# A change to a kernel

A Trainium2 kernel in Tile for eight cores. Each change is traced through the code before it is run; then its result is given, and at the end why.

## The inputs

From the reference program:

~~~python
kernel_name = 'mk_perceiver_d1_seqx_r4_db39cf'
~~~

The reference program's inputs, by name, type and shape, before any split over the cores:

~~~text
x: bfloat16 [1, 256, 1024]
ctx_4096: bfloat16 [1, 4096, 1024]
L0_xattn_Wq: bfloat16 [1024, 4096]
L0_xattn_Wk: bfloat16 [1024, 512]
L0_xattn_Wv: bfloat16 [1024, 512]
L0_xattn_Wo: bfloat16 [4096, 1024]
L0_attn_qkv_w: bfloat16 [12288, 1024]
L0_attn_out_w: bfloat16 [1024, 4096]
L0_attn_gate_w: bfloat16 [4096, 1024]
L0_attn_norm_w: bfloat16 [4096]
L0_ffn_A: bfloat16 [4, 16, 1024]
L0_ffn_B: bfloat16 [4, 1024, 16]
L0_ffn_Wr: bfloat16 [4, 1024]
~~~

## The kernel

This version passes the check below.

~~~python
import math
import numpy as np
import ml_dtypes
import concourse.bass as bass
from concourse import mybir
BF = mybir.dt.bfloat16
F32 = mybir.dt.float32
ACT = mybir.ActivationFunctionType
ALU = mybir.AluOpType
CORES = ("core_a", "core_b", "hbm")
def input_shard_spec():
    return {
        "ctx_4096": (None, CORES, None),
        "L0_xattn_Wq": (None, CORES),
        "L0_xattn_Wo": (CORES, None),
        "L0_attn_qkv_w": (CORES, None),
        "L0_attn_out_w": (None, CORES),
        "L0_attn_gate_w": (CORES, None),
        "L0_attn_norm_w": (CORES,),
    }
def _decay_table():
    H = 32
    base = 1.0 / 2.0 ** (8.0 / H)
    factor = 1.0 - 1 / (32 - 1 + 1e-05) + 1e-05
    slope = base ** (np.arange(H) + 1.0) * factor
    f = np.arange(256)
    diff = f[None, :] - np.arange(128)[:, None]
    d = 0.125 * np.where(diff >= 0, np.exp(-slope[:, None, None] * np.maximum(diff, 0)), 0.0)
    d = d.reshape(8, 4, 128, 2, 128).transpose(0, 2, 3, 1, 4).reshape(8, 128, 1024)
    return np.ascontiguousarray(d).astype(ml_dtypes.bfloat16)
def kernel(tc, ins, outs):
    nc = tc.nc
    x = ins["x"][0]
    ctx = ins["ctx_4096"][0]
    Wq, Wk, Wv, Wo = (ins["L0_xattn_" + n] for n in ("Wq", "Wk", "Wv", "Wo"))
    qkv_w, out_w, gate_w, norm_w = (ins["L0_attn_" + n] for n in ("qkv_w", "out_w", "gate_w", "norm_w"))
    A, B, Wr = (ins["L0_ffn_" + n] for n in ("A", "B", "Wr"))
    out = outs[0][0]
    cbf = np.zeros((128, 256), np.float32)
    cbf[:, :128] = np.eye(128)
    cbf[:, 128:] = 1.0
    cst_bf = nc.inline_tensor(cbf.astype(ml_dtypes.bfloat16), name="cst_bf")
    a = np.arange(128)
    cst_m = nc.inline_tensor(((a[:, None] % 16 == a[None, :] % 16) * 0.125).astype(np.float32), name="cst_m")
    cst_d = nc.inline_tensor(_decay_table(), name="cst_d")
    from contextlib import ExitStack
    with ExitStack() as es:
        E = es.enter_context
        pool = E(tc.sbuf_pool(name="main", bufs=1))
        pp = E(tc.sbuf_pool(name="pt", bufs=8))
        sm = E(tc.sbuf_pool(name="small", bufs=1))
        phase = ExitStack()
        bank = [phase.enter_context(tc.psum_pool(name="pa", bufs=8))]
        def T(name, shape, dt=BF, p=None, tag=None):
            return (p or pool).tile(shape, dt, name=name, tag=tag or name)
        def PT():
            return bank[0].tile([128, 1024], BF, name="t", tag="t")
        def PF():
            return bank[0].tile([128, 512], F32, name="t", tag="t")
        E(tc.manual_schedule(engines={mybir.EngineType.PE, mybir.EngineType.Activation, mybir.EngineType.DVE, mybir.EngineType.Pool}))
        pid = nc.gpsimd.partition_id()
        cb = T("cb", [128, 256])
        xs = T("xs", [128, 2, 1024], tag="xs")
        cx = T("cx", [128, 4, 1024])
        wk = T("wk", [128, 8, 512])
        wv = T("wv", [128, 8, 512])
        wkg = T("wkg", [128, 8, 128])
        wvg = T("wvg", [128, 8, 128])
        wq = T("wq", [128, 8, 512])
        wo = T("wo", [128, 4, 1024])
        X = [None if j in (0, 1, 3, 4) else T("X%d" % j, [128, 64, 32]) for j in range(8)]
        ow = T("ow", [128, 8, 512])
        nw = T("nw", [128, 4])
        dt_ = T("dt", [128, 2, 4, 128])
        mm = T("mm", [128, 128], F32)
        aw = T("aw", [72, 1024])
        bnat = T("bnat", [128, 8, 64])
        xown = [T("xown%d" % t, [128, 128]) for t in range(2)]
        cr = ctx.rearrange("(p k) c -> p k c", k=4)
        wkr = Wk.rearrange("(k p) n -> p k n", p=128)
        wvr = Wv.rearrange("(k p) n -> p k n", p=128)
        nc.sync.dma_start(out=cx[:, 0, :], in_=cr[:, 0, :])
        nc.scalar.dma_start(out=cb[:], in_=cst_bf[:, :])
        nc.sync.dma_start(out=cx[:, 1, :], in_=cr[:, 1, :])
        nc.scalar.dma_start(out=cx[:, 2, :], in_=cr[:, 2, :])
        nc.sync.dma_start(out=cx[:, 3, :], in_=cr[:, 3, :])
        for i in range(4):
            (nc.scalar, nc.sync)[i % 2].dma_start(out=wk[:, 2 * i : 2 * i + 2, :], in_=wkr[:, 2 * i : 2 * i + 2, :])
        nc.sync.dma_start(out=xs[:], in_=x.rearrange("(t p) c -> p t c", t=2))
        for i in range(2):
            nc.sync.dma_start(out=wv[:, 4 * i : 4 * i + 4, :], in_=wvr[:, 4 * i : 4 * i + 4, :])
        nc.sync.dma_start(out=wq[:], in_=Wq.rearrange("(k p) n -> p k n", p=128))
        warm = sm.tile([128, 1], F32, name="warm")
        nc.vector.memset(warm[:], 0.0)
        wz = T("wz", [128, 512], tag="oS")
        nc.vector.memset(wz[:], 0.0)
        f = PF()
        for _ in range(6):
            nc.tensor.matmul(f[:], lhsT=wz[:, 0:128], rhs=wz[:], start=True, stop=True)
        nc.scalar.activation(out=warm[:], in_=warm[:], func=ACT.Exp)
        g = pid // 2
        gs = nc.gpsimd.snap(g * 128)
        nc.gpsimd.tensor_copy(out=wkg[:], in_=wk[:, :, bass.ds(gs, 128)])
        JS = (2, 0, 1, 3, 4, 5, 6, 7)
        SYNC = mybir.DependencyInfo(mybir.DependencyClass.Sync, mybir.DependencyReason.DATA)
        def late(o, i, after, eng=nc.sync):
            d = eng.dma_start(out=o, in_=i)
            tc.add_manual_dep(d.ins, after.ins.name, SYNC, reason="bulk loads behind the exchanges of K and V")
        def load_x(j, after):
            for J in range(4):
                c = 128 * j + 32 * J
                late(X[j][32 * J : 32 * J + 32, 0:48, :], qkv_w[:, c : c + 32].rearrange("(B a) e -> a B e", a=32), after)
        def loads_after_k(after):
            late(wo[:], Wo.rearrange("(h p) n -> p h n", p=128), after)
            load_x(2, after)
        def loads_after_v(after):
            pid_sp = nc.sync.partition_id()
            late(aw[0:64, :], A.rearrange("e r c -> (e r) c"), after)
            late(aw[64:68, :], Wr[:, :], after)
            late(aw[68:72, :], Wr[:, :], after)
            for j in JS[1:]:
                load_x(j, after)
            for t in range(2):
                late(xown[t][:], x[bass.ds(pid_sp * 16 + 128 * t, 16), :].rearrange("p (j n) -> j p n", j=8), after)
            late(mm[:], cst_m[:, :], after)
            for j in JS:
                for J in range(4):
                    c = 128 * j + 32 * J
                    late(X[j][32 * J : 32 * J + 32, 48:64, :], gate_w[:, c : c + 32].rearrange("(B a) e -> a B e", a=32), after)
            with nc.allow_non_contiguous_dma(reason="512 gains"):
                late(nw[:], norm_w.rearrange("(h p) -> p h", p=128), after)
            late(dt_[:].rearrange("p k h f -> p (k h f)"), cst_d[bass.ds(pid_sp, 1), :, :].rearrange("o p f -> p (o f)"), after)
            owr = out_w.rearrange("(k p) n -> p k n", p=128)
            for k in range(4):
                late(ow[:, 2 * k : 2 * k + 2, :], owr[:, 2 * k : 2 * k + 2, :], after)
            for e in range(4):
                late(bnat[:, :, e * 16 : e * 16 + 16], B[e].rearrange("(k p) r -> p k r", p=128), after)
            for h in range(4):
                for J in range(4):
                    c = 128 * h + 32 * J
                    late(Xo[32 * J : 32 * J + 32, h], out_w[:, c : c + 32].rearrange("(B a) e -> a B e", a=32), after)
        ident = cb[:, 0:128]
        ones = cb[:, 128:256]
        mhalf = T("mhalf", [128, 1], F32, sm)
        nc.gpsimd.memset(mhalf[:], -0.5)
        kb = T("kb", [128, 8, 512])
        vb = T("vb", [128, 8, 4, 128])
        kr = T("kr", [128, 8, 512])
        vr = T("vr", [128, 8, 512])
        pair = lambda name, shape, dt=BF, tag=None: [T("%s%d" % (name, t), shape, dt, tag=tag and "%s%d" % (tag, t)) for t in range(2)]
        y1 = pair("y1_", [128, 8, 128], tag="y")
        y1r = pair("y1r", [128, 8, 128])
        ho = pair("ho", [128, 8, 16])
        hT = pair("hT", [128, 8, 8, 16])
        y2 = pair("y2_", [128, 8, 128], tag="y")
        y2r = pair("y2r", [128, 8, 128])
        ss = pair("ss", [128, 8], F32)
        ssr = pair("ssr", [128, 8], F32)
        ex = pair("ex", [128, 72], F32)
        exr = pair("exr", [16, 8, 72], F32)
        fo = pair("fo", [128, 128])
        far = [T("far%d" % k, [128, 8 if k == 0 else 4, 128]) for k in range(3)]
        cc = E(
            tc.collective(
                replica_groups=[list(range(8))],
                shared_outs=[kr[:], vr[:]] + [b[t][:] for b in (y1r, hT, y2r, ssr, exr) for t in range(2)] + [f[:] for f in far],
                sems=15,
            )
        )
        def xchg(k, dst, src, **kw):
            inc = cc.remote_dma_broadcast_einops(dst, src, remote_sem=cc.sems[k], **kw)
            cc.wait_inc(cc.sems[k], inc, acquire=[dst])
        def ln_stats(src, n):
            st = sm.tile([128, 2, 6], F32, name="st%d" % n)
            mv = sm.tile([128, 2], F32, name="mv%d" % n)
            rs = sm.tile([128, 1], F32, name="rs%d" % n)
            for h in range(2):
                nc.vector.bn_stats(out=st[:, h, :], in_=src[:, h * 512 : h * 512 + 512])
            nc.vector.bn_aggr(out=mv[:], in_=st[:].rearrange("p a b -> p (a b)"))
            nc.vector.tensor_scalar(out=rs[:], in0=mv[:, 1:2], scalar1=1e-5, scalar2=None, op0=ALU.add)
            nc.gpsimd.tensor_tensor(out=rs[:], in0=rs[:], in1=mhalf[:], op=ALU.pow)
            return mv, rs
        def ln_apply(src, dst, mv, rs):
            nc.vector.tensor_scalar(out=dst, in0=src, scalar1=mv[:, 0:1], scalar2=rs[:], op0=ALU.subtract, op1=ALU.mult)
        xn = T("xn", [128, 2, 1024], tag="xn")
        xT = T("xT", [128, 8, 2, 128], tag="xT")
        cT = T("cT", [128, 8, 4, 128], tag="cT")
        for k in range(4):
            tp = PT()
            for j in range(8):
                nc.tensor.transpose(tp[:, j * 128 : j * 128 + 128], cx[:, k, j * 128 : j * 128 + 128], ident)
            (nc.scalar.copy if k % 2 else nc.vector.tensor_copy)(out=cT[:, :, k, :], in_=tp[:].rearrange("p (j n) -> p j n", j=8))
        ln = [ln_stats(xs[:, t, :], t) for t in range(2)]
        nc.gpsimd.tensor_copy(out=wvg[:], in_=wv[:, :, bass.ds(gs, 128)])
        ks = [PF() for _ in range(4)]
        def k_mm(gi, j):
            nc.tensor.matmul(ks[gi][:], lhsT=wk[:, j, gi * 128 : gi * 128 + 128], rhs=cT[:, j].rearrange("p k n -> p (k n)"), start=j == 0, stop=j == 7)
        for j in range(4):
            for gi in range(4):
                k_mm(gi, j)
        for gi in range(4):
            for j in range(4, 8):
                k_mm(gi, j)
            nc.vector.tensor_copy(out=kb[:, 2 * gi, :], in_=ks[gi][:])
            nc.scalar.copy(out=kb[:, 2 * gi + 1, :], in_=ks[gi][:])
        xchg(0, kr[:], kb[:], rearrange="R p S f -> S p R f")
        loads_after_k(cc.last_trigger)
        for t in range(2):
            ln_apply(xs[:, t, :], xn[:, t, :], *ln[t])
        vb2 = vb[:].rearrange("p (g u) k d -> p g u k d", u=2)
        def v_rows(k):
            f = PF()
            for j in range(8):
                nc.tensor.matmul(f[:], lhsT=cT[:, j, k, :], rhs=wv[:, j, :], start=j == 0, stop=j == 7)
            fv = f[:].rearrange("p (g d) -> p g d", g=4)
            nc.vector.tensor_copy(out=vb2[:, :, 0, k, :], in_=fv)
            nc.scalar.copy(out=vb2[:, :, 1, k, :], in_=fv)
        for k in range(3):
            v_rows(k)
        for t in range(2):
            tp = PT()
            for j in range(8):
                nc.tensor.transpose(tp[:, j * 128 : j * 128 + 128], xn[:, t, j * 128 : j * 128 + 128], ident)
            (nc.scalar.copy if t % 2 else nc.vector.tensor_copy)(out=xT[:, :, t, :], in_=tp[:].rearrange("p (j n) -> p j n", j=8))
        v_rows(3)
        xchg(1, vr[:], vb[:].rearrange("p s k d -> p s (k d)"), rearrange="R p S f -> S p R f")
        Xo = T("Xo", [128, 4, 32, 32], tag="kb")
        X01 = T("X01", [128, 2, 64, 32], tag="vb")
        X[0:2] = [X01[:, j] for j in range(2)]
        X34 = T("X34", [128, 2, 64, 32], tag="wq")
        X[3:5] = [X34[:, j] for j in range(2)]
        v_sent = cc.last_trigger
        loads_after_v(v_sent)
        qT = T("qT", [128, 2, 4, 128])
        for u in range(2):
            f = PF()
            for h in range(2):
                for j in range(8):
                    nc.tensor.matmul(f[:, h * 256 : h * 256 + 256], lhsT=wq[:, j, (2 * u + h) * 128 : (2 * u + h) * 128 + 128], rhs=xT[:, j].rearrange("p t n -> p (t n)"), start=j == 0, stop=j == 7)
            (nc.scalar.copy, nc.vector.tensor_copy)[u](out=qT[:, :, 2 * u : 2 * u + 2, :].rearrange("p t h n -> p h t n"), in_=f[:].rearrange("p (h t n) -> p h t n", h=2, t=2))
        kl = T("kl", [128, 256])
        vl = T("vl", [128, 256])
        f = PF()
        for j in range(8):
            nc.tensor.matmul(f[:, 0:256], lhsT=wkg[:, j, :], rhs=xT[:, j].rearrange("p t n -> p (t n)"), start=j == 0, stop=j == 7)
        nc.vector.tensor_copy(out=kl[:], in_=f[:, 0:256])
        f = PF()
        for t in range(2):
            for j in range(8):
                nc.tensor.matmul(f[:, t * 128 : t * 128 + 128], lhsT=xT[:, j, t, :], rhs=wvg[:, j, :], start=j == 0, stop=j == 7)
        nc.vector.tensor_copy(out=vl[:], in_=f[:, 0:256])
        ktiles = [(kl, kl[:, t * 128 : t * 128 + 128], vl[:, t * 128 : t * 128 + 128]) for t in range(2)]
        for k in range(4):
            for r in range(8):
                ktiles.append((kr, kr[:, r, k * 128 : k * 128 + 128], vr[:, r, k * 128 : k * 128 + 128]))
        NK = len(ktiles)
        scale = 1.0 / math.sqrt(128.0)
        phase.close()
        phase = ExitStack()
        po = E(tc.psum_pool(name="po", bufs=1, side="right", reuse_waits="tile"))
        bank[0] = E(tc.psum_pool(name="pm", bufs=1, side="right", reuse_waits="tile"))
        ps = phase.enter_context(tc.psum_pool(name="ps", bufs=3, reuse_waits="tile"))
        o = [PF(), po.tile([128, 512], F32, name="o1")]
        pts = []
        acc = pair("acc", [128, 3, 1024])
        NP = NK // 2
        GROUPS = ((nc.vector, (0, 3, 4, 6, 7)), (nc.vector, (9, 10, 12, 13, 15)), (nc.gpsimd, (1, 2, 5, 8, 11, 14)))
        def scores(n):
            t, i = divmod(n, NP)
            s = ps.tile([128, 1024], F32, name="s", tag="s")
            for u in range(2):
                nc.tensor.matmul(s[:, u * 512 : u * 512 + 512], lhsT=ktiles[2 * i + u][1], rhs=qT[:, t].rearrange("p h n -> p (h n)"), start=True, stop=True)
            p = pp.tile([128, 1024], BF, name="p", tag="p")
            nc.scalar.activation(out=p[:], in_=s[:], func=ACT.Exp, scale=scale)
            pts.append(p)
        def sums(n):
            t, i = divmod(n, NP)
            for k, (eng, members) in enumerate(GROUPS):
                if i in members[1:]:
                    first = i == members[1]
                    eng.tensor_add(out=acc[t][:, k, :], in0=pts[t * NP + members[0]][:] if first else acc[t][:, k, :], in1=pts[n][:])
        def av(n):
            t, i = divmod(n, NP)
            for u in range(2):
                nc.tensor.matmul(o[t][:], lhsT=ktiles[2 * i + u][2], rhs=pts[n][:, u * 512 : u * 512 + 512], start=i == 0 and u == 0, stop=i == NP - 1 and u == 1)
        wT = [T("wT%d" % k, [128, 2, 2048], tag=g) for k, g in enumerate(("cx", "cT", "wk", "wv"))]
        def w_cols(j, n0, n1):
            return wT[j // 2][:, j % 2, n0:n1]
        TRANSPOSES = [(j, k) for j in JS for k in range(3)] + [(j, 3) for j in JS] + [(8 + h, k) for h in range(4) for k in range(2)]
        nblk = 0
        def blocks(n):
            nonlocal nblk
            for j, k in TRANSPOSES[nblk : nblk + n]:
                if j < 8:
                    src, dst = X[j][:, 16 * k : 16 * k + 16, :], w_cols(j, 512 * k, 512 * k + 512)
                else:
                    src, dst = Xo[:, j - 8, 16 * k : 16 * k + 16, :], owT[:, j - 8, 512 * k : 512 * k + 512]
                nc.vector.transpose(dst, src.rearrange("p b e -> p (b e)"))
            nblk += n
        ENG = (mybir.EngineType.PE, mybir.EngineType.Activation, mybir.EngineType.DVE, mybir.EngineType.Pool, mybir.EngineType.SP)
        def in_range(sums, n):
            ok = sm.tile([128, 4], F32, name="ok%d" % n)
            okb = sm.tile([128, 1], BF, name="okb%d" % n)
            nc.vector.tensor_scalar(out=ok[:], in0=sums, scalar1=1e-18, scalar2=None, op0=ALU.is_ge)
            nc.vector.scalar_tensor_tensor(out=ok[:], in0=sums, scalar=1e18, in1=ok[:], op0=ALU.is_le, op1=ALU.mult)
            nc.vector.tensor_reduce(out=okb[:], in_=ok[:], axis=mybir.AxisListType.X, op=ALU.min)
            return okb
        def exact(q, dst):
            mx = pp.tile([128, 1024], BF, name="p", tag="p")[:, 0:512]
            sd = T("sd", [128, 3, 512], F32, tag="acc0")
            mb = T("mb", [128, 512], F32, tag="xs")
            mq8 = sm.tile([128, 4], BF, name="mq8", tag="mq8")
            def each(body):
                for t in range(2):
                    body(kl[:, t * 128 : t * 128 + 128], vl[:, t * 128 : t * 128 + 128])
                with tc.For_i(0, 4096, 128) as i:
                    body(kr[:].rearrange("p r f -> p (r f)")[:, bass.ds(i, 128)], vr[:].rearrange("p r f -> p (r f)")[:, bass.ds(i, 128)])
            def score(kap):
                f = PF()
                nc.tensor.matmul(f[:], lhsT=kap, rhs=q, start=True, stop=True)
                return f
            def pass_max(kap, vap):
                nc.vector.tensor_max(out=mx, in0=score(kap)[:], in1=mx)
            def pass_sum(kap, vap):
                nc.vector.tensor_sub(out=sd[:, 0, :], in0=score(kap)[:], in1=mb[:])
                p = pp.tile([128, 1024], BF, name="p", tag="p")
                nc.scalar.activation(out=p[:, 0:512], in_=sd[:, 0, :], func=ACT.Exp, scale=scale)
                for n, w in ((1, vap), (2, ones)):
                    f = PF()
                    nc.tensor.matmul(f[:], lhsT=w, rhs=p[:, 0:512], start=True, stop=True)
                    nc.vector.tensor_add(out=sd[:, n, :], in0=f[:], in1=sd[:, n, :])
            nc.vector.memset(mx, -3.0e38)
            each(pass_max)
            tp = PT()
            for c in range(4):
                nc.tensor.transpose(tp[:, c * 128 : c * 128 + 128], mx[:, c * 128 : c * 128 + 128], ident)
            nc.vector.tensor_reduce(out=mq8[:], in_=tp[:, 0:512].rearrange("p (c k) -> p c k", c=4), axis=mybir.AxisListType.X, op=ALU.max)
            f = PF()
            for c in range(4):
                nc.tensor.matmul(f[:, c * 128 : c * 128 + 128], lhsT=mq8[:, c : c + 1].to_broadcast([128, 128]), rhs=ident, start=True, stop=True)
            nc.vector.tensor_copy(out=mb[:], in_=f[:])
            nc.vector.memset(sd[:, 1:3, :], 0.0)
            each(pass_sum)
            nc.vector.reciprocal(out=sd[:, 2, :], in_=sd[:, 2, :])
            nc.vector.tensor_mul(out=dst, in0=sd[:, 1, :], in1=sd[:, 2, :])
        oS = pair("oS", [128, 512])
        oT = pair("oT", [128, 4, 128])
        rl = [sm.tile([128, 4], F32, name="rl%d" % t) for t in range(2)]
        rb = [sm.tile([128, 4], BF, name="rb%d" % t) for t in range(2)]
        def row_sums(t):
            l = PF()
            srcs = [acc[t][:, k, :] for k in range(3)] + [pts[t * NP + NP - 1][:]]
            for n, src in enumerate(srcs):
                for c in range(8):
                    nc.tensor.matmul(l[:, n * 8 + c : n * 8 + c + 1], lhsT=src[:, c * 128 : c * 128 + 128], rhs=ones[:, 0:1], start=True, stop=True)
            nc.vector.tensor_reduce(out=rl[t][:], in_=l[:, 0:32].rearrange("p (n h) -> p h n", h=4), axis=mybir.AxisListType.X, op=ALU.add)
            with nc.allow_low_precision("weights in bf16"):
                nc.vector.reciprocal(out=rb[t][:], in_=rl[t][:])
            okb[t] = in_range(rl[t][:], t)
        def normalise(t):
            R = PF()
            for h in range(4):
                nc.tensor.matmul(R[:, h * 128 : h * 128 + 128], lhsT=rb[t][:, h : h + 1].to_broadcast([128, 128]), rhs=ident, start=True, stop=True)
            nc.vector.tensor_mul(out=oT[t][:].rearrange("p h n -> p (h n)"), in0=R[:], in1=oS[t][:])
        def guard(t):
            fine = nc.values_load(cnt[t][0:1, 0:1], engines=ENG, min_val=0, max_val=128)
            with tc.If(fine != 128):
                exact(qT[:, t].rearrange("p h n -> p (h n)"), oT[t][:].rearrange("p h n -> p (h n)"))
        def project(lhs, w, y, u, cp):
            cps = cp if isinstance(cp, tuple) else (cp,)
            n = 512 // len(cps)
            for k, c in enumerate(cps):
                f = PF()
                a = u * 512 + k * n
                for h in range(4):
                    nc.tensor.matmul(f[:, 0:n], lhsT=lhs[:, h, :], rhs=w[:, h, a : a + n], start=h == 0, stop=h == 3)
                c(out=y[:, a // 128 : (a + n) // 128, :].rearrange("p j n -> p (j n)"), in_=f[:, 0:n])
        def send_rows(k, y, yr):
            xchg(k, yr[:], y[:], rearrange="R (S p) j n -> S (j p) R n")
        epsr = sm.tile([128, 3], F32, name="epsr")
        nc.gpsimd.memset(epsr[:], 0.0)
        nc.gpsimd.memset(epsr[:, 1:2], 1e-5)
        class Stats:
            def __init__(self, n):
                self.st = sm.tile([128, 6], F32, name="bst%d" % n)
                self.mv = sm.tile([128, 3], F32, name="bmv%d" % n)
                self.mo = sm.tile([128, 3], F32, name="bmo%d" % n)
                self.va = sm.tile([128, 1], F32, name="bva%d" % n)
                self.rs = sm.tile([128, 1], F32, name="brs%d" % n)
                self.mean = self.mo[:, 0:1]
            def parts(self, src):
                mv = self.mv
                nc.vector.bn_stats(out=self.st[:], in_=src)
                nc.vector.bn_aggr(out=mv[:, 0:2], in_=self.st[:])
                nc.vector.scalar_tensor_tensor(out=mv[:, 1:2], in0=mv[:, 0:1], scalar=mv[:, 0:1], in1=mv[:, 1:2], op0=ALU.mult, op1=ALU.add)
                nc.vector.tensor_scalar(out=mv[:, 2:3], in0=mv[:, 0:1], scalar1=-1.0, scalar2=None, op0=ALU.mult)
            def join(self):
                f = PF()
                nc.tensor.matmul(f[:, 0:3], lhsT=mm[:], rhs=epsr[:], start=True, stop=False)
                nc.tensor.matmul(f[:, 0:3], lhsT=mm[:], rhs=self.mv[:], start=False, stop=True)
                nc.vector.tensor_copy(out=self.mo[:], in_=f[:, 0:3])
                nc.vector.scalar_tensor_tensor(out=self.va[:], in0=self.mo[:, 0:1], scalar=self.mo[:, 2:3], in1=self.mo[:, 1:2], op0=ALU.mult, op1=ALU.add)
                nc.gpsimd.tensor_tensor(out=self.rs[:], in0=self.va[:], in1=mhalf[:], op=ALU.pow)
        def sum_sources(yr, extra=None):
            f = PF()
            for r in range(8):
                nc.tensor.matmul(f[:, 0:128], lhsT=ident, rhs=yr[:, r, :], start=r == 0, stop=r == 7 and extra is None)
            if extra is not None:
                nc.tensor.matmul(f[:, 0:128], lhsT=ident, rhs=extra, start=False, stop=True)
            return f
        x1 = pair("x1_", [128, 128], F32)
        h1 = pair("h1_", [128, 128])
        st1 = [Stats(1 + t) for t in range(2)]
        def residual1(t):
            f = sum_sources(y1r[t], xown[t][:])
            nc.vector.tensor_copy(out=x1[t][:], in_=f[:, 0:128])
            st1[t].parts(x1[t][:])
        def rows_norm(t):
            nc.vector.tensor_scalar(out=h1[t][:], in0=x1[t][:], scalar1=st1[t].mean, scalar2=st1[t].rs[:], op0=ALU.subtract, op1=ALU.mult)
        def rows_out(t):
            tp = PT()
            nc.tensor.transpose(tp[:, 0:128], h1[t][:], ident)
            nc.vector.tensor_copy(out=ho[t][:].rearrange("c j p -> c (j p)"), in_=tp[:, 0:128])
            xchg(4 + t, hT[t][:].rearrange("c r j p -> c r (j p)"), ho[t][:].rearrange("c j p -> c (j p)"), repeat="R c f -> S c R f")
        awm = sm.tile([72, 1], F32, name="awm")
        okb = [None, None]
        cnt = [sm.tile([1, 1], mybir.dt.int32, name="cnt%d" % t) for t in range(2)]
        def flag(t):
            f = PF()
            nc.tensor.matmul(f[0:1, 0:1], lhsT=okb[t][:], rhs=ones[:, 0:1], start=True, stop=True)
            nc.vector.tensor_copy(out=cnt[t][:], in_=f[0:1, 0:1])
        HOOKS = {
            19: lambda: nc.scalar.copy(out=oS[0][:], in_=o[0][:]),
            21: lambda: row_sums(0),
            22: lambda: normalise(0),
            23: lambda: flag(0),
            25: lambda: (guard(0), project(oT[0], wo, y1[0], 0, nc.vector.tensor_copy)),
            26: lambda: (project(oT[0], wo, y1[0], 1, nc.vector.tensor_copy), send_rows(2, y1[0], y1r[0])),
            29: lambda: residual1(0),
            31: lambda: st1[0].join(),
            33: lambda: rows_norm(0),
        }
        def center_a():
            nc.vector.tensor_reduce(out=awm[:], in_=aw[:], axis=mybir.AxisListType.X, op=ALU.add)
            nc.vector.tensor_scalar(out=awm[:], in0=awm[:], scalar1=1.0 / 1024, scalar2=None, op0=ALU.mult)
            nc.vector.tensor_scalar(out=aw[:], in0=aw[:], scalar1=awm[:], scalar2=None, op0=ALU.subtract)
        HOOKS[12] = center_a
        BLOCKS = {0: 1, 1: 1, 2: 1} | {n: 1 for n in range(6, 19)} | {n: 1 for n in (19, 20, 24, 25, 27, 28, 30, 32)} | {33: 2}
        for n in range(2 * NP):
            if n in HOOKS:
                HOOKS[n]()
            scores(n)
            if n >= 2:
                av(n - 2)
            if n >= 1:
                sums(n - 1)
            blocks(BLOCKS.get(n, 0))
        sums(2 * NP - 1)
        av(2 * NP - 2)
        av(2 * NP - 1)
        phase.close()
        phase = E(ExitStack())
        bank[0] = phase.enter_context(tc.psum_pool(name="pc", bufs=6, reuse_waits="tile"))
        CP = (nc.vector.tensor_copy, nc.scalar.copy)
        hc = T("hc", [128, 2, 8, 128], tag="xn")
        vs = T("vs", [128, 2, 512], tag="wkg")
        gt = pair("gt", [128, 4, 128])
        GT = T("GT", [128, 2, 4, 128], tag="wvg")
        sq = pair("sq", [128, 4, 128], tag="oS")
        qk = T("qk", [128, 2, 4, 2, 128], tag="xT")
        sT = T("sT", [128, 3, 4, 128], tag="acc0")
        nwh = sm.tile([128, 4], F32, name="nwh")
        def proj(t, n0, dst):
            for j in range(8):
                nc.tensor.matmul(dst, lhsT=w_cols(j, n0, n0 + 128), rhs=hT[t][:, :, j, :], start=j == 0, stop=j == 7)
        th = [T("th%d" % i, [128, 512], F32, tag=g) for i, g in enumerate(("wkt", "xs"))]
        turn = [0]
        def silu2(dst, f):
            h = th[turn[0] % 2]
            turn[0] += 1
            nc.scalar.activation(out=h[:], in_=f[:], func=ACT.Tanh, scale=0.5)
            nc.vector.scalar_tensor_tensor(out=dst, in0=h[:], scalar=1.0, in1=f[:], op0=ALU.add, op1=ALU.mult)
        def qk_head(t, h, s):
            for k in range(2):
                c = (h % 2 * 2 + k) * 128
                proj(t, 384 * h + 128 * k, s[:, c : c + 128])
            if h % 2:
                silu2(qk[:, t, h - 1 : h + 1].rearrange("p h k n -> p (h k n)"), s)
        def qk_proj(t, u):
            s = PF()
            for h in (2 * u, 2 * u + 1):
                qk_head(t, h, s)
        def v_proj(t):
            nc.gpsimd.tensor_copy(out=hc[:, t, 4:8, :].rearrange("c j (r i) -> c j r i", r=8), in_=hT[t][:, :, 4:8, :].rearrange("c r j i -> c j r i"))
            nc.vector.tensor_copy(out=hc[:, t, 0:4, :].rearrange("c j (r i) -> c j r i", r=8), in_=hT[t][:, :, 0:4, :].rearrange("c r j i -> c j r i"))
        def v_mm(t):
            f = PF()
            for j in range(8):
                nc.tensor.matmul(f[:], lhsT=hc[:, t, j, :], rhs=w_cols(j, 0, 1536).rearrange("c (h k n) -> c h k n", h=4, k=3)[:, :, 2, :], start=j == 0, stop=j == 7)
            silu2(vs[:, t, :], f)
        gps = [None, None]
        def gates_mm(t, u):
            if u == 0:
                gps[t] = PF()
            for h in (2 * u, 2 * u + 1):
                proj(t, 1536 + 128 * h, gps[t][:, h * 128 : h * 128 + 128])
        def gates(t):
            nc.scalar.activation(out=gt[t][:].rearrange("p h n -> p (h n)"), in_=gps[t][:], func=ACT.Tanh, scale=0.5)
            nc.vector.scalar_tensor_tensor(out=gt[t][:], in0=gt[t][:], scalar=1.0, in1=nwh[:].unsqueeze(2).to_broadcast([128, 4, 128]), op0=ALU.add, op1=ALU.mult)
        def decayed(t, tk):
            f = PF()
            for h in range(4):
                nc.tensor.matmul(f[:, h * 128 : h * 128 + 128], lhsT=qk[:, tk, h, 1, :], rhs=qk[:, t, h, 0, :], start=True, stop=True)
            nc.vector.tensor_mul(out=sT[:, t + tk].rearrange("p h n -> p (h n)"), in0=f[:], in1=dt_[:, t - tk].rearrange("p h n -> p (h n)"))
        def mix(t):
            f = PF()
            for h in range(4):
                for tk in range(t + 1):
                    nc.tensor.matmul(f[:, h * 128 : h * 128 + 128], lhsT=vs[:, tk, h * 128 : h * 128 + 128], rhs=sT[:, t + tk, h, :], start=tk == 0, stop=tk == t)
            nc.vector.tensor_mul(out=GT[:, t].rearrange("p h n -> p (h n)"), in0=f[:], in1=gt[t][:].rearrange("p h n -> p (h n)"))
            nc.scalar.activation(out=sq[t][:].rearrange("p h n -> p (h n)"), in_=f[:], func=ACT.Square)
        def send_ss(t):
            f = PF()
            for h in range(4):
                nc.tensor.matmul(f[:, 0:1], lhsT=sq[t][:, h, :], rhs=ones[:, 0:1], start=h == 0, stop=h == 3)
            nc.vector.tensor_copy(out=ss[t][:], in_=f[:, 0:1].to_broadcast([128, 8]))
            xchg(6 + t, ssr[t][:], ss[t][:], rearrange="R (S p) j -> S (j p) R")
        awT = T("awT", [128, 8, 72])
        w2 = T("w2", [128, 4, 72])
        bT = T("bT", [64, 8, 128])
        def a_transposed():
            tp = PT()
            for j in range(8):
                nc.tensor.transpose(tp[:, j * 72 : j * 72 + 72], aw[:, j * 128 : j * 128 + 128], ident[0:72, 0:72])
            nc.vector.tensor_copy(out=awT[:].rearrange("p j n -> p (j n)"), in_=tp[:, 0 : 8 * 72])
            nc.vector.tensor_scalar(out=awT[:, :, 68:72], in0=awT[:, :, 68:72], scalar1=0.5, scalar2=None, op0=ALU.mult)
        def out_a():
            f = PF()
            for h in range(4):
                for j in range(8):
                    nc.tensor.matmul(f[:, h * 72 : h * 72 + 72], lhsT=ow[:, j, h * 128 : h * 128 + 128], rhs=awT[:, j, :], start=j == 0, stop=j == 7)
            nc.vector.tensor_copy(out=w2[:].rearrange("p h n -> p (h n)"), in_=f[:, 0 : 4 * 72])
        def b_transposed():
            tp = PT()
            for j in range(8):
                nc.tensor.transpose(tp[0:64, j * 128 : j * 128 + 128], bnat[:, j, :], ident)
            nc.scalar.mul(out=bT[:].rearrange("p j n -> p (j n)"), in_=tp[0:64, :], mul=4.0)
        def send_ext(t):
            f = PF()
            for h in range(4):
                nc.tensor.matmul(f[:, 0:72], lhsT=GT[:, t, h, :], rhs=w2[:, h, :], start=h == 0, stop=h == 3)
            nc.vector.tensor_copy(out=ex[t][:], in_=f[:, 0:72])
            xchg(10 + t, exr[t][:], ex[t][:], rearrange="R (S p) n -> S p R n")
        sd1 = [sm.tile([16, 1], F32, name="sd1%d" % t) for t in range(2)]
        xa = pair("xa", [16, 72], F32)
        def own_a(t):
            f = PF()
            for j in range(8):
                nc.tensor.matmul(f[0:16, 0:72], lhsT=ho[t][:, j, :], rhs=awT[:, j, :], start=j == 0, stop=j == 7)
            nc.vector.tensor_mul(out=sd1[t][:], in0=st1[t].va[0:16, :], in1=st1[t].rs[0:16, :])
            nc.vector.tensor_scalar(out=xa[t][:], in0=f[0:16, 0:72], scalar1=sd1[t][:], scalar2=None, op0=ALU.mult)
        rv = [sm.tile([128, 1], F32, name="rv%d" % t) for t in range(2)]
        x2 = pair("x2_", [128, 128], F32)
        st2 = [Stats(3 + t) for t in range(2)]
        z = [sm.tile([16, 76], F32, name="z%d" % t) for t in range(2)]
        ya = [sm.tile([16, 72], F32, name="ya%d" % t) for t in range(2)]
        top = [sm.tile([16, 8], F32, name="top%d" % t) for t in range(2)]
        gd = [sm.tile([16, 4], F32, name="gd%d" % t) for t in range(2)]
        mk = [sm.tile([16, 4], F32, name="mk%d" % t) for t in range(2)]
        mq = [sm.tile([16, 64], F32, name="mq%d" % t) for t in range(2)]
        ge = [sm.tile([16, 4], F32, name="ge%d" % t) for t in range(2)]
        gm = [sm.tile([16, 64], BF, name="gm%d" % t) for t in range(2)]
        Z = [sm.tile([64, 240], BF, name="Z%d" % t) for t in range(2)]
        for t in range(2):
            nc.gpsimd.memset(z[t][:, 72:76], -3.0e38)
            nc.gpsimd.memset(Z[t][:], 0.0)
        def inv_rms(t):
            nc.vector.tensor_reduce(out=rv[t][:], in_=ssr[t][:], axis=mybir.AxisListType.X, op=ALU.add)
            nc.vector.tensor_scalar(out=rv[t][:], in0=rv[t][:], scalar1=1.0 / 4096, scalar2=1e-5, op0=ALU.mult, op1=ALU.add)
            nc.gpsimd.tensor_tensor(out=rv[t][:], in0=rv[t][:], in1=mhalf[:], op=ALU.pow)
        def residual2(t):
            f = sum_sources(y2r[t])
            nc.vector.scalar_tensor_tensor(out=x2[t][:], in0=f[:, 0:128], scalar=rv[t][:], in1=x1[t][:], op0=ALU.mult, op1=ALU.add)
            st2[t].parts(x2[t][:])
        def ext_sum(t):
            nc.vector.tensor_reduce(out=ya[t][:], in_=exr[t][:].rearrange("p r n -> p n r"), axis=mybir.AxisListType.X, op=ALU.add)
        def logits(t):
            nc.vector.scalar_tensor_tensor(out=z[t][:, 0:72], in0=ya[t][:], scalar=rv[t][0:16, :], in1=xa[t][:], op0=ALU.mult, op1=ALU.add)
            nc.vector.max(out=top[t][:], in_=z[t][:, 68:76])
            nc.vector.tensor_scalar(out=gd[t][:], in0=z[t][:, 64:68], scalar1=top[t][:, 0:1], scalar2=top[t][:, 1:2], op0=ALU.subtract, op1=ALU.subtract)
            nc.vector.tensor_scalar(out=mk[t][:], in0=z[t][:, 68:72], scalar1=top[t][:, 1:2], scalar2=0.5, op0=ALU.is_ge, op1=ALU.mult)
            nc.vector.tensor_mul(out=mq[t][:].rearrange("p (e r) -> p e r", e=4), in0=z[t][:, 0:64].rearrange("p (e r) -> p e r", e=4), in1=mk[t][:].unsqueeze(2).to_broadcast([16, 4, 16]))
        def experts_gate(t):
            rs2 = st2[t].rs
            nc.scalar.activation(out=gd[t][:], in_=gd[t][:], func=ACT.Tanh, scale=rs2[0:16, :])
            nc.vector.tensor_scalar(out=ge[t][:], in0=gd[t][:], scalar1=1.0, scalar2=rs2[0:16, :], op0=ALU.add, op1=ALU.mult)
            nc.vector.tensor_mul(out=gm[t][:].rearrange("p (e r) -> p e r", e=4), in0=mq[t][:].rearrange("p (e r) -> p e r", e=4), in1=ge[t][:].unsqueeze(2).to_broadcast([16, 4, 16]))
        def experts_place(t):
            tp = PT()
            nc.tensor.transpose(tp[0:64, 0:16], gm[t][:], ident[0:16, 0:16])
            nc.vector.tensor_copy(out=Z[t][:, 112:128], in_=tp[0:64, 0:16])
        def rows_final(t):
            f = PF()
            for j in range(8):
                nc.tensor.matmul(f[:, 0:128], lhsT=Z[t][:, (7 - j) * 16 : (7 - j) * 16 + 128], rhs=bT[:, j, :], start=j == 0, stop=j == 7)
            nc.vector.tensor_add(out=fo[t][:], in0=f[:, 0:128], in1=x2[t][:])
            if t == 0:
                xchg(12, far[0][:], fo[t][:], repeat="R (j p) n -> S (R p) j n", sizes={"p": 16})
                nc.sync.dma_start(out=out[0:128, :], in_=far[0][:].rearrange("p j n -> p (j n)"))
                return
            for u in range(2):
                xchg(13 + u, far[1 + u][:], fo[t][64 * u : 64 * u + 64], repeat="R (j p) n -> S (R p) j n", sizes={"p": 16})
            for u in range(2):
                nc.sync.dma_start(out=out[128:256, 512 * u : 512 * u + 512], in_=far[1 + u][:].rearrange("p j n -> p (j n)"))
        owT = T("owT", [128, 4, 1024], tag="vb")
        nc.scalar.copy(out=oS[1][:], in_=o[1][:])
        rows_out(0)
        row_sums(1)
        a_transposed()
        normalise(1)
        flag(1)
        guard(1)
        project(oT[1], wo, y1[1], 0, CP[0])
        project(oT[1], wo, y1[1], 1, CP)
        send_rows(3, y1[1], y1r[1])
        nc.vector.tensor_scalar(out=nwh[:], in0=nw[:], scalar1=0.5, scalar2=None, op0=ALU.mult)
        v_proj(0)
        qk_proj(0, 0)
        blocks(30 - nblk)
        v_mm(0)
        blocks(2)
        residual1(1)
        qk_proj(0, 1)
        blocks(2)
        st1[1].join()
        gates_mm(0, 0)
        decayed(0, 0)
        rows_norm(1)
        gates_mm(0, 1)
        rows_out(1)
        gates(0)
        blocks(2)
        out_a()
        mix(0)
        blocks(4)
        own_a(0)
        project(GT[:, 0], owT, y2[0], 0, CP[0])
        send_ss(0)
        send_ext(0)
        project(GT[:, 0], owT, y2[0], 1, CP[1])
        send_rows(8, y2[0], y2r[0])
        v_proj(1)
        qk_proj(1, 0)
        inv_rms(0)
        qk_proj(1, 1)
        ext_sum(0)
        logits(0)
        v_mm(1)
        residual2(0)
        decayed(1, 0)
        decayed(1, 1)
        st2[0].join()
        gates_mm(1, 0)
        experts_gate(0)
        gates_mm(1, 1)
        gates(1)
        own_a(1)
        mix(1)
        b_transposed()
        experts_place(0)
        send_ext(1)
        project(GT[:, 1], owT, y2[1], 0, CP[1])
        send_ss(1)
        project(GT[:, 1], owT, y2[1], 1, CP)
        send_rows(9, y2[1], y2r[1])
        rows_final(0)
        inv_rms(1)
        ext_sum(1)
        residual2(1)
        st2[1].join()
        logits(1)
        experts_gate(1)
        experts_place(1)
        rows_final(1)
~~~

## The check

Each version is built for the chip and then run in the instruction-level simulator with its race detector on. The run must end, and the outputs must be finite and agree with the reference within bounds. A version can fail by a data race, a semaphore race, a deadlock, NaN or inf, wrong values, a read of memory that it has not written, or a refusal by the build. The simulator fills memory that was never written with NaN and refuses most reads of bytes that still belong to an earlier tile. Tile gives a tile its slot at its first write; tiles of one tag take their slots in the order in which the code first writes them, while other ready work may be reordered; a deadlock over slots is found when the kernel is built.

## Change 1, to the kernel above

~~~diff
--- before.py
+++ after.py
@@ -135,10 +135,6 @@
                 late(ow[:, 2 * k : 2 * k + 2, :], owr[:, 2 * k : 2 * k + 2, :], after)
             for e in range(4):
                 late(bnat[:, :, e * 16 : e * 16 + 16], B[e].rearrange("(k p) r -> p k r", p=128), after)
-            for h in range(4):
-                for J in range(4):
-                    c = 128 * h + 32 * J
-                    late(Xo[32 * J : 32 * J + 32, h], out_w[:, c : c + 32].rearrange("(B a) e -> a B e", a=32), after)
         ident = cb[:, 0:128]
         ones = cb[:, 128:256]
         mhalf = T("mhalf", [128, 1], F32, sm)
@@ -224,7 +220,6 @@
             (nc.scalar.copy if t % 2 else nc.vector.tensor_copy)(out=xT[:, :, t, :], in_=tp[:].rearrange("p (j n) -> p j n", j=8))
         v_rows(3)
         xchg(1, vr[:], vb[:].rearrange("p s k d -> p s (k d)"), rearrange="R p S f -> S p R f")
-        Xo = T("Xo", [128, 4, 32, 32], tag="kb")
         X01 = T("X01", [128, 2, 64, 32], tag="vb")
         X[0:2] = [X01[:, j] for j in range(2)]
         X34 = T("X34", [128, 2, 64, 32], tag="wq")
@@ -286,17 +281,18 @@
         wT = [T("wT%d" % k, [128, 2, 2048], tag=g) for k, g in enumerate(("cx", "cT", "wk", "wv"))]
         def w_cols(j, n0, n1):
             return wT[j // 2][:, j % 2, n0:n1]
-        TRANSPOSES = [(j, k) for j in JS for k in range(3)] + [(j, 3) for j in JS] + [(8 + h, k) for h in range(4) for k in range(2)]
+        TRANSPOSES = [(j, k) for j in JS for k in range(3)] + [(j, 3) for j in JS]
         nblk = 0
         def blocks(n):
             nonlocal nblk
             for j, k in TRANSPOSES[nblk : nblk + n]:
-                if j < 8:
-                    src, dst = X[j][:, 16 * k : 16 * k + 16, :], w_cols(j, 512 * k, 512 * k + 512)
-                else:
-                    src, dst = Xo[:, j - 8, 16 * k : 16 * k + 16, :], owT[:, j - 8, 512 * k : 512 * k + 512]
-                nc.vector.transpose(dst, src.rearrange("p b e -> p (b e)"))
+                nc.vector.transpose(w_cols(j, 512 * k, 512 * k + 512), X[j][:, 16 * k : 16 * k + 16, :].rearrange("p b e -> p (b e)"))
             nblk += n
+        def o_block(h, cp):
+            tp = PT()
+            for j in range(8):
+                nc.tensor.transpose(tp[:, j * 128 : j * 128 + 128], ow[:, j, h * 128 : h * 128 + 128], ident)
+            cp(out=owT[:, h, :], in_=tp[:])
         ENG = (mybir.EngineType.PE, mybir.EngineType.Activation, mybir.EngineType.DVE, mybir.EngineType.Pool, mybir.EngineType.SP)
         def in_range(sums, n):
             ok = sm.tile([128, 4], F32, name="ok%d" % n)
@@ -445,16 +441,17 @@
             nc.vector.tensor_scalar(out=awm[:], in0=awm[:], scalar1=1.0 / 1024, scalar2=None, op0=ALU.mult)
             nc.vector.tensor_scalar(out=aw[:], in0=aw[:], scalar1=awm[:], scalar2=None, op0=ALU.subtract)
         HOOKS[12] = center_a
-        BLOCKS = {0: 1, 1: 1, 2: 1} | {n: 1 for n in range(6, 19)} | {n: 1 for n in (19, 20, 24, 25, 27, 28, 30, 32)} | {33: 2}
+        BLOCKS = {0: 1, 1: 1, 2: 1} | {n: 1 for n in range(6, 19)} | {n: 1 for n in (19, 20, 25, 26, 27, 28, 30, 32)} | {33: 2}
         for n in range(2 * NP):
             if n in HOOKS:
                 HOOKS[n]()
             scores(n)
             if n >= 2:
                 av(n - 2)
-            if n >= 1:
-                sums(n - 1)
+            if n >= 2:
+                sums(n - 2)
             blocks(BLOCKS.get(n, 0))
+        sums(2 * NP - 2)
         sums(2 * NP - 1)
         av(2 * NP - 2)
         av(2 * NP - 1)
@@ -612,13 +609,14 @@
                 xchg(13 + u, far[1 + u][:], fo[t][64 * u : 64 * u + 64], repeat="R (j p) n -> S (R p) j n", sizes={"p": 16})
             for u in range(2):
                 nc.sync.dma_start(out=out[128:256, 512 * u : 512 * u + 512], in_=far[1 + u][:].rearrange("p j n -> p (j n)"))
-        owT = T("owT", [128, 4, 1024], tag="vb")
+        owT = T("owT", [128, 4, 1024], tag="kb")
         nc.scalar.copy(out=oS[1][:], in_=o[1][:])
         rows_out(0)
         row_sums(1)
-        a_transposed()
+        o_block(0, CP[1])
         normalise(1)
         flag(1)
+        o_block(1, CP[1])
         guard(1)
         project(oT[1], wo, y1[1], 0, CP[0])
         project(oT[1], wo, y1[1], 1, CP)
@@ -626,23 +624,24 @@
         nc.vector.tensor_scalar(out=nwh[:], in0=nw[:], scalar1=0.5, scalar2=None, op0=ALU.mult)
         v_proj(0)
         qk_proj(0, 0)
-        blocks(30 - nblk)
+        blocks(28 - nblk)
         v_mm(0)
-        blocks(2)
+        a_transposed()
         residual1(1)
         qk_proj(0, 1)
         blocks(2)
+        o_block(2, CP[1])
         st1[1].join()
-        gates_mm(0, 0)
+        o_block(3, CP[1])
         decayed(0, 0)
         rows_norm(1)
+        blocks(2)
+        gates_mm(0, 0)
+        rows_out(1)
         gates_mm(0, 1)
-        rows_out(1)
         gates(0)
-        blocks(2)
         out_a()
         mix(0)
-        blocks(4)
         own_a(0)
         project(GT[:, 0], owT, y2[0], 0, CP[0])
         send_ss(0)
@@ -654,25 +653,25 @@
         inv_rms(0)
         qk_proj(1, 1)
         ext_sum(0)
-        logits(0)
         v_mm(1)
         residual2(0)
         decayed(1, 0)
         decayed(1, 1)
+        gates_mm(1, 0)
         st2[0].join()
-        gates_mm(1, 0)
-        experts_gate(0)
+        logits(0)
         gates_mm(1, 1)
         gates(1)
         own_a(1)
+        experts_gate(0)
         mix(1)
         b_transposed()
-        experts_place(0)
         send_ext(1)
         project(GT[:, 1], owT, y2[1], 0, CP[1])
         send_ss(1)
         project(GT[:, 1], owT, y2[1], 1, CP)
         send_rows(9, y2[1], y2r[1])
+        experts_place(0)
         rows_final(0)
         inv_rms(1)
         ext_sum(1)
~~~

### Trace

1. The diff, in order.
 - `loads_after_v`: the 16 DMAs into `Xo` go.
 - The tile `Xo` (tag `kb`) goes.
 - `TRANSPOSES` loses its eight `(8 + h, k)` entries. `blocks` handles only `X[j]`. `o_block(h, cp)` is new: eight PE transposes of `ow` into a `PT()` tile, then one copy into `owT[:, h, :]`.
 - `BLOCKS`: keys 19, 20, 24, 25 become 19, 20, 25, 26. `sums` lags by two instead of one, with `sums(2 * NP - 2)` added after the loop.
 - `owT` moves from tag `vb` to tag `kb`.
 - Tail: four `o_block` calls are added, `a_transposed` moves later, the `blocks` calls are recounted, and `gates_mm(0, 0)`, `rows_out(1)` and `gates_mm(0, 1)` are reordered.
 - Second half: `logits(0)`, `gates_mm(1, 0)`, `experts_gate(0)` and `experts_place(0)` move.

2. Does any reader of `Xo` remain? Its users were the DMAs, the `else` arm of `blocks` and the tile line, and all three are removed. The removed DMAs carried their own dependency on `after`, and no instruction that remains reads what they loaded. No dangling name remains.

3. Does `o_block` give the same `owT`? The old route placed `out_w[32B+a, 128h+32J+e]` at `Xo[32J+a, h, B, e]`. The 32×32 vector transpose moved it to partition 32J+e, column 32B+a, so `owT[n, h, row] = out_w[row, 128h+n]`. The new route has `ow[p, j, n] = out_w[128j+p, n]` through `"(k p) n -> p k n"`. The transpose of `ow[:, j, h*128 : h*128+128]` puts element [n, p] at `tp[n, 128j+p]`, which is `out_w[128j+p, 128h+n]`. The layouts are equal for j=0, j=4 and j=7 alike, and columns 0 to 1023 are all filled.

4. Is each operand legal? `tp` is 1024 bf16, or 2048 bytes: one bank. The transpose is bf16 in and bf16 out at unit step and even length. The Trainium skill's PSUM page says such a transpose writes 2-byte slots in pairs as 4-byte words, and each element lands right where every pair is an aligned word; runs of 128 starting at multiples of 256 bytes satisfy that. It also clears the bank's bits and overwrites, so eight transposes into one bank do not add up. `CP[1]` is `nc.scalar.copy`; ScalarE may read any dtype from PSUM and writes bf16 to SBUF. `CP` is assigned before the first call, and `PT()` looks up `bank[0]`, which is then `pc`.

5. Who writes `ow` before the read? The four `late(ow[...])` loads cover k pairs 0-1 to 6-7, all issued in `loads_after_v`, earlier in program order. `out_a` reads the same tile. The PE read therefore has a writer for every byte.

6. Slot of `owT`: tag `kb` holds `kb` (8×512×2 = 8192 bytes), then `owT` (4×1024×2 = 8192 bytes). The first write is the scalar copy of `o_block(0)`. Could it overwrite `kb` while `xchg(0, kr[:], kb[:], ...)` still reads it? The broadcast takes `kb[:]` as source, an access of the tile, so the release that lets `owT` have the slot depends on it. The wait is placed on ScalarE now and not on the DMA queue. The broadcast is issued long before the attention loop and depends on nothing after it, so no cycle forms. Tag `vb` keeps `vb` and `X01`, and `X01` no longer needs a release.

7. Slots of the `p` tiles with the longer lag: `bufs=8`, so for `pts[n+8]` it is enough that `pts[n]` and the tiles before it are released. NK = 2+32 = 34 and NP = 17.
 - First trips: at n=0 and n=1 neither `av` nor `sums` runs. At n=2 both take 0; `sums(0)` emits nothing because 0 is only a `members[0]`. `pts[0]` is last read by `sums(3)` at n=5, and `pts[8]` is written at n=8.
 - Middle: `pts[9]` and `pts[10]` are read by `sums(10)` at n=12, against needs at n=17 and n=18. `pts[16]` is read by `row_sums(0)` at hook 21, against need at n=24.
 - Last: the loop ends with `sums(31)`; then `sums(32)` (i=15, group two) and `sums(33)` (i=16, in no group) follow. Every index 0 to 33 is summed once, in the same order.

8. Does `guard(0)` at hook 25 break this? `exact` takes one `mx` and three `p` tiles of tag `p`, after 25 tiles. They want four free slots, which are there once the tiles up to `pts[20]` are released. By then `sums` has reached 22. `pts[17]` is last read by `sums(20)`, `pts[18]` and `pts[19]` by `sums(19)`, `pts[20]` by `sums(20)`; `av` has also reached 22. `scores(25)` to `scores(28)` then each want a free slot: `pts[21]` is read by `sums(21)`; `pts[22]` by `sums(22)` at n=24; `pts[23]` by `sums(23)` at n=25; `pts[24]` by `sums(24)` at n=26. Each release precedes the need in program order, so there is no deadlock.

9. Is `acc[0]` complete at `row_sums(0)`? Its last addition is `sums(15)` (vector) at n=17, and `sums(14)` on gpsimd is at n=16. Hook 21 is later. `sd` with tag `acc0` in `guard(0)` follows at hook 25. For t=1, `sums(32)` precedes `row_sums(1)`. Closed.

10. Count of `blocks`: the loop does 3 + 13 + 8 + 2 = 26 of 32 entries. Entries 0 to 23 (k 0 to 2, every j) fill columns 0 to 1535; entries 24 to 31 fill 1536 to 2047. `qk_proj(0, 0)` reads columns below 1536 with 26 done. `blocks(28 - nblk)` gives 28, `blocks(2)` gives 30, and the `blocks(2)` after `rows_norm(1)` gives 32. `gates_mm(0, 0)`, which reads from 1536 up, comes straight after that one. Is the last block placed too late? No: it is one line earlier, and the matmul depends on the written tile.

11. Order in the tail. `a_transposed` precedes `out_a` and `own_a(0)`, and `center_a` ran at hook 12. All four `o_block` calls precede `project(GT[:, 0], owT, ...)`. `rows_norm(1)` precedes `rows_out(1)`, and `st1[1].join()` precedes `rows_norm(1)`.

12. PSUM in `pc`, six slots of tag `t`. The only tile held across other allocations is `gps[t]`. For t=0 the `rows_out(1)` tile comes in between; for t=1, the `st2[0].join()` tile. Two live at once is within six. Every other tile is consumed by lines directly after it on engines in written order, so no slot wait reaches forward.

13. Second half. `logits(0)` needs `ya` (`ext_sum(0)`), `rv` (`inv_rms(0)`) and `xa` (`own_a(0)`): all earlier. `experts_gate(0)` needs `gd` and `mq` from `logits(0)` and `rs` from `st2[0].join()`: both earlier. `experts_place(0)` precedes `rows_final(0)`, and `b_transposed` precedes both. `gates_mm(1, 0)` reads `hT[1]`, already waited for by `v_proj(1)` and `qk_proj`.

14. Order of the exchanges after the loop: 4, 3, 5, 6, 10, 8, 11, 7, 9, 12, 13, 14 both before and after. Each semaphore index still serves one exchange, so no new wait is shared and no core waits for a send placed behind that wait.

15. Weighing: no fault was found. The riskiest new access is the ScalarE write of `owT` into the slot of `kb`, closed by `xchg(0, kr[:], kb[:], ...)` being a recorded reader of that tile. Next is the `sums` lag against eight `p` slots, closed by step 8. The forecast is that the version passes.

Verdict before the run: it passes the check (chance of passing: 90 in 100).

### Result

The version passed the check.

## Why change 1 passed

A near version deadlocked:

~~~text
concourse.bass_interp.DeadlockException: Deadlock detected!
Tile owT_1102 (needed by I-1158, InstTensorCopy from kernel.py::295) is waiting for a slot of tag 'vb' of pool 'main' (bufs=1); all of that tag's slots are held by X01_370.
If the tiles on a line above must be live at the same time, raise bufs= for their tag or give some of them another tag.
Core 0, ins I-1177, InstTensorCopy from kernel.py::295 deadlocked waiting for instruction I-1158, InstTensorCopy from kernel.py::295 to start in instruction I-1177
Core 0, ins I-1180, InstTensorLoad from kernel.py::362 deadlocked waiting for instruction I-1177, InstTensorCopy from kernel.py::295 to start in instruction I-1180
[cut]
~~~

From that version to this one:

~~~diff
--- before.py
+++ after.py
@@ -610,5 +610,5 @@
             for u in range(2):
                 nc.sync.dma_start(out=out[128:256, 512 * u : 512 * u + 512], in_=far[1 + u][:].rearrange("p j n -> p (j n)"))
-        owT = T("owT", [128, 4, 1024], tag="vb")
+        owT = T("owT", [128, 4, 1024], tag="kb")
         nc.scalar.copy(out=oS[1][:], in_=o[1][:])
         rows_out(0)
~~~

The riskiest place is the slot that `owT` takes, because this change moves its first write forward. `o_block(0, CP[1])` now makes it on ScalarE, ahead of `guard(1)`. With `tag="kb"` the slot's earlier tile is `kb`. Its last reader is the send `xchg(0, kr[:], kb[:], ...)`, issued before the attention loop, so nothing later in the code is needed for its release.

The near version differs only in `tag="vb"`. There the slot's holder is `X01`, which carries `X[0]` and `X[1]`. The attention loop runs 26 of the 32 entries of `TRANSPOSES`, numbers 0 to 25. Entry 26 is `(1, 3)`, which still reads `X01`, and it runs in `blocks(28 - nblk)`, after both early `o_block` calls and `guard(1)`.

The message names the wait: `owT_1102` needs the slot held by `X01_370`. I-1177 waits for I-1158, and the InstTensorLoad I-1180 waits for I-1177; these are likely the second `o_block` copy and the flag load of `guard(1)`. The DVE transpose that would free `X01` stands after `guard(1)` and after `qk_proj(0, 0)`, whose DVE step needs a ScalarE Tanh that is queued behind the blocked copies. The message shows only that `X01` still held the slot; that a slot is freed only after all accesses of its tile is how Tile releases it.

The original kernel could keep `vb`: there `owT` was first written by entry 32, after entry 26 on the same engine.

The trace in hindsight. The forecast was right. Step 6 decided it: the last reader of `kb` is the early `xchg(0, ...)`, so `owT` gets its slot without waiting for later code. Step 10's count of 26 loop entries is the number that makes `vb` fail, though the trace did not connect it with that tag.

The pass settles the doubts of steps 7 and 8 about the eight `p` slots and of step 12 about the PSUM slots, as far as the build and simulator go; the chip was not run.

To carry over. When a change moves the first write of a tile that shares a one-slot tag, list the remaining accesses, reads and writes, of the tile now in that slot. Check that each stands before the new first write, or at least waits for nothing queued behind that write.
